# Two-layer metaformer with linear and softmax attention, each followed by routed experts

A Trainium2 kernel in raw Bass, and a series of changes to it. Each change is traced through the code, then its result is given.

The kernel runs two layers over 2048 tokens, an attention block and then a top-two mixture of experts, as five instruction streams ordered only by semaphores. After each attention the tensor and vector engines compute router scores and prefix counts and sort the 4096 token-expert pairs into 32 blocks of 128 slots, which gives the tables `expert`, `token` and `dest`. The gpsimd stream gathers token rows by `token` and later scatters finished blocks to `y_dram` by `dest`. For each item a block of up weights is copied into one of three `w_block` slots; the tensor engine multiplies, the scalar and vector engines apply the activation, and the sums go to `y_acc`. Counters such as `m.w`, `m.up`, `m.h_in` and `m.down` carry one increment per item and guard the filling and the reuse of the rotating slots.

## The inputs

The reference program's inputs, by name, type and shape:

~~~text
x: float32 [8, 128, 16, 16]
L0_conv_w_qkv: float32 [384, 128, 1, 1]
L0_conv_w_dw: float32 [384, 1, 5, 5]
L0_conv_w_pw: float32 [384, 8, 1, 1]
L0_conv_w_proj: float32 [128, 256, 1, 1]
L0_conv_bn_gamma: float32 [128]
L0_conv_bn_beta: float32 [128]
L0_conv_bn_mean: float32 [128]
L0_conv_bn_var: float32 [128]
L0_ffn_gate_w: float32 [8, 128]
L0_ffn_w1: float32 [8, 128, 512]
L0_ffn_b1: float32 [8, 512]
L0_ffn_w2: float32 [8, 512, 128]
L0_ffn_b2: float32 [8, 128]
L1_conv_wq: float32 [128, 128]
L1_conv_bq: float32 [128]
L1_conv_wk: float32 [128, 128]
L1_conv_bk: float32 [128]
L1_conv_wv: float32 [128, 128]
L1_conv_bv: float32 [128]
L1_conv_wo: float32 [128, 128]
L1_conv_bo: float32 [128]
L1_ffn_router_w: float32 [16, 128]
L1_ffn_gate_w: float32 [16, 128, 256]
L1_ffn_up_w: float32 [16, 128, 256]
L1_ffn_down_w: float32 [16, 256, 128]
~~~

## The kernel

This version passes the check below. Parts that the changes do not touch are left out, as marked.

~~~python
from contextlib import ExitStack
import concourse.bass as bass
from concourse import mybir
F32 = mybir.dt.float32
F16 = mybir.dt.float16
I32 = mybir.dt.int32
ALU = mybir.AluOpType
ACT = mybir.ActivationFunctionType
AX = mybir.AxisListType
C = 128
B, HW = 8, 16
S = HW * HW
T = B * S
CH = 512
NCH = T // CH
TT = T // 128
HD = 16
KS = 5
EDGE = KS // 2
G8 = 8
NG = 3 * C // G8
GT = C // G8
NH = C // HD
GU = 4
UPT = GT // GU
ORDER = (1, 2, 0)
UNITS = [(t, v) for t in ORDER for v in range(UPT)]
CWR = 3
STEPS = {3 * n + 1: (0, n) for n in range(B + 3)} | {4 * 2 * UPT + 6 + n: (1, n) for n in range(B + 1)}
MAPS_AHEAD = 4
# ... lines 31 to 33 left out
LN_C_EPS, LN_T_EPS, BN_EPS, DIV_EPS = 1e-6, 1e-5, 1e-5, 1e-15
W1_LOADS = 4
RING = 8
NB = 2 * T // 128
def item_count(experts):
    return NB + experts - 1
NI0, NI1 = item_count(E0), item_count(E1)
def turned_by(n):
    return min(NB, 1 + 3 * n // 2)
ATT_SCALE = float(C) ** -0.5
V_BANKS = (6, 7, 2, 3)
P_BANKS = (3, 6)
MASKED = -1e30
def metaformer(nc, x, w_qkv, w_dw, w_pw, w_proj, bn_gamma, bn_beta, bn_mean, bn_var,
# ... lines 48 to 51 left out
    tok_dram = [nc.dram_tensor(f"tok{r}", (T, C), F32, kind="Internal").ap() for r in range(2)]
    y_dram = [nc.dram_tensor(f"y{r}", (2 * T, C), F32, kind="Internal").ap() for r in range(2)]
    ctx = ExitStack()
    with ctx:
        def sb(name, shape, dt=F32, own=ctx):
            return own.enter_context(nc.sbuf_tensor(name, shape, dt))
        def sem(name):
            return ctx.enter_context(nc.semaphore(name))
        bank = [ctx.enter_context(nc.psum_tensor(f"bank{i}", [128, CH], F32)) for i in range(8)]
# ... lines 61 to 78 left out
        SM = {n: i for i, n in enumerate(
# ... lines 80 to 82 left out
        SMROWS = B1ROW + E0 * M0
        bn = sb("bn", [128, 4])
        def vec(name):
            return wT[:, W_SM, SM[name]:SM[name] + 1]
# ... lines 87 to 222 left out
        def nd_bank(i):
            return 6 + i % 2 if i < B else (6, 7, 3)[(i - B) % 3]
        def conv_send(queue, u, i):
            t, v = UNITS[u]
            g = v * GU + i
            queue.dma_start(heads_agg[t][G8 * g:G8 * (g + 1), :, :, :].rearrange("p x y b -> p x (y b)"),
                            conv_out[:, u % 2, i, :]).then_inc(conv_sent[u % 2], 16)
# ... lines 230 to 240 left out
        def chunk(t, c, n=CH):
            return t[:, c * n:(c + 1) * n]
        @block.sync
        def _(sp):
# ... lines 245 to 247 left out
            def rows_store(r):
                for c in range(NCH):
                    sp.wait_ge(rows_copied, TT * r + 4 * c + 4)
                    sp.dma_start(tok_dram[r][c * CH:(c + 1) * CH, :].rearrange("(t p) c -> p t c", p=128),
                                 chunk(ln_sq, c).rearrange("p (t c) -> p t c", c=C)).then_inc(rows_out[r], 16)
            def y_load(r):
                sp.wait_ge(moe[r].scattered, 16 * NB)
                for c in range(NCH):
                    for k, dst in enumerate((xc, ln_sq)):
                        sp.dma_start(chunk(dst, c).rearrange("p (t c) -> p t c", c=C),
                                     y_dram[r][k * T + c * CH:k * T + (c + 1) * CH, :]
                                     .rearrange("(t p) c -> p t c", p=128)).then_inc(y_in[c], 16)
# ... lines 260 to 263 left out
            for i, v in enumerate((bn_gamma, bn_beta, bn_mean, bn_var, bq, bk, bv, bo)):
                sp.dma_start(wraw[i:i + 1, W_SM, :], v.rearrange("(a n) -> a n", a=1)).then_inc(w_in, 16)
            sp.dma_start(wraw[ROUT0:ROUT0 + E0, W_SM, :], gate_w).then_inc(w_in, 16)
            sp.dma_start(wraw[ROUT1:ROUT1 + E1, W_SM, :], router_w).then_inc(w_in, 16)
            sp.dma_start(wraw[B1ROW:SMROWS, W_SM, :], b1.rearrange("e (k p) -> (e k) p", p=128)).then_inc(w_in, 16)
# ... lines 269 to 285 left out
            sp.dma_start(w_up0[:, :].rearrange("p (e f) -> p e f", e=E0), w1.rearrange("e c f -> c e f"))\
                .then_inc(moe_w[0], 16)
            sp.dma_start(w_down0[:, :].rearrange("p (e h) -> p e h", h=C), w2.rearrange("e (k p) h -> p (e k) h", p=128))\
                .then_inc(moe_w[0], 16)
            sp.wait_ge(x1_ready, NCH)
            sp.dma_start(b2_all[:, :], b2.rearrange("(a e) f -> a (e f)", a=1).broadcast_to([128, E0 * C]))\
                .then_inc(moe_w[0], 16)
            rows_store(0)
            w_up1_v = w_up1[:, :].rearrange("p (e g f) -> p e g f", e=E1, g=2)
            w_down1_v = w_down1[:, :].rearrange("p (e k h) -> p e k h", e=E1, k=2)
            for i in range(W1_LOADS):
                es = slice(i * E1 // W1_LOADS, (i + 1) * E1 // W1_LOADS)
                sp.wait_ge(moe[0].turned, 4 * i + 4)
                sp.dma_start(w_up1_v[:, es, 0, :], gate_ws[es].rearrange("e c f -> c e f")).then_inc(moe_w[1], 16)
                sp.dma_start(w_up1_v[:, es, 1, :], up_ws[es].rearrange("e c f -> c e f")).then_inc(moe_w[1], 16)
                sp.dma_start(w_down1_v[:, es, :, :], down_ws[es].rearrange("e (k p) h -> p e k h", p=128))\
                    .then_inc(moe_w[1], 16)
            y_load(0)
            rows_store(1)
# ... lines 305 to 310 left out
        NLOADS = 1 + 8 + 3 + 4
        @block.gpsimd
        def _(pool):
# ... lines 314 to 345 left out
                               pattern=[[-HD, 128 // HD], [0, HD]], channel_multiplier=1).then_inc(att_consts, 1)
            pool.wait_ge(att_consts, 2)
            pool.affine_select(out=v, in_=v, compare_op=ALU.is_ge, fill=0.0, base=HD - 1,
                               pattern=[[HD, 128 // HD], [0, HD]], channel_multiplier=-1).then_inc(att_consts, 1)
            pool.memset(kvT[:, :, :, 128:129], 1.0).then_inc(kv_ones, 1)
            for e in range(E1):
                pool.memset(rank[:, e:e + 1], float(E1 - e)).then_inc(tables, 1)
            pool.memset(before[:, :], 1.0).then_inc(tables, 1)
            pool.wait_ge(tables, E1 + 1)
            pool.affine_select(out=before[:, :], in_=before[:, :], compare_op=ALU.is_gt, fill=0.0, base=0,
                               pattern=[[1, 128]], channel_multiplier=-1).then_inc(tables, 1)
            def table(out, pattern, base, step):
                pool.iota(out, pattern, base=base, channel_multiplier=step,
                          allow_small_or_imprecise_dtypes=True).then_inc(tables, 1)
            table(place_id[:, :, :], [[1, 128], [0, 2 * TT]], 0, 0)
            table(pair_id[:, 0, :], [[128, TT]], 0, 1)
            table(pair_id[:, 1, :], [[128, TT]], -T, 1)
            table(col_id[:, :], [[0, 1]], 0, 1)
            table(item_id[:, :], [[1, NI1]], 0, 0)
            table(passed[:, :, :], [[128, NI1], [-128, E1 - 1]], 0, 0)
            pool.memset(ones16[:, :], 1.0).then_inc(tables, 1)
            pool.memset(end_cols[:, :, :], 1.0).then_inc(tables, 1)
            pool.wait_ge(tables, E1 + 10)
            pool.affine_select(out=passed[:, :, :], in_=passed[:, :, :], compare_op=ALU.is_ge, fill=1e6,
                               base=NB - 1, pattern=[[-1, NI1], [1, E1 - 1]], channel_multiplier=0).then_inc(tables, 1)
            pool.affine_select(out=end_cols[:, :, :], in_=end_cols[:, :, :], compare_op=ALU.is_gt, fill=0.0,
                               base=TT, pattern=[[-128, 2], [TT, E1]], channel_multiplier=-1).then_inc(tables, 1)
            pool.wait_ge(band_out, 9)
            for u in range(len(UNITS)):
                for i in (0, 2):
                    build_weights(pool, u, i)
            def moe_pool(r, E):
# ... lines 378 to 380 left out
                pool.wait_ge(rows_out[r], 16 * NCH)
                pool.wait_ge(rt_table, 3 * r + 2)
                for j in range(NB):
                    if j >= RING:
                        pool.wait_ge(m.turned, j - RING + 1)
                    pool.indirect_dma_start(
                        out=x_rows[:, j % RING, :], out_offset=None, in_=tok_dram[r],
                        in_offset=bass.IndirectOffsetOnAxis(ap=token[r][:, j:j + 1], axis=0))\
                        .then_inc(m.gathered[j % RING], 16)
                pool.wait_ge(rt_table, 3 * r + 3)
                for s in range(NB):
                    pool.wait_ge(m.y, s + E)
                    pool.indirect_dma_start(
                        out=y_dram[r], in_=y_acc[:, s * C:(s + 1) * C], in_offset=None,
                        out_offset=bass.IndirectOffsetOnAxis(ap=dest[r][:, s:s + 1], axis=0))\
                        .then_inc(m.scattered, 16)
            moe_pool(0, E0)
            moe_pool(1, E1)
        @block.scalar
        def _(act):
            def tile_rows(w):
                return w.rearrange("(h t d) k -> t h d k", t=3, d=HD)
# ... lines 403 to 405 left out
            def load_table(func):
                act.activation(act_scratch[:, :], eps[:, 0:1], func)
            def ln_roots(n, e, between=None):
                load_table(ACT.Sqrt)
                for c in range(NCH):
                    act.wait_ge(ln_cent, NCH * n + c + 1)
                    act.activation(chunk(ln_sq, c), bank[c][:, :], ACT.Square).then_inc(ln_sqd, 1)
                if between:
                    between()
                for c in range(NCH):
                    act.wait_ge(ln_var, NCH * n + c + 1)
                    act.activation(ln_r[:, 0, 4 * c:4 * c + 4], bank[4 + c][:, 0:4], ACT.Sqrt,
                                   bias=eps[:, e:e + 1]).then_inc(ln_root, 1)
            act.wait_ge(norm_consts, 9)
            def turn_dw():
                act.wait_ge(qkv_in, 16 * 5)
                act.activation(dw_row[:, :, :, :].rearrange("g k i c -> g i k c"), dw_raw[:, :, :, :], ACT.Copy)\
                    .then_inc(dw_rows_in, 1)
            ln_roots(0, 0, turn_dw)
            def heads(n, t):
                for c in range(NCH):
                    act.wait_ge(qkv_mm, NCH * n + c + 1)
                    src = bank[c][:, :].rearrange("p (b y x) -> p b y x", b=2, y=HW)
                    def to(m):
                        return m[:, :, :, 2 * c:2 * c + 2].rearrange("p x y b -> p b y x")
                    if t == 0:
                        act.activation(to(q_relu), src, ACT.Relu).then_inc(q_relued, 1)
                    act.activation(to(heads_raw[t]), src, ACT.Copy).then_inc(head_a, 1)
            heads(0, ORDER[0])
            for k in range(9):
                act.wait_ge(band_mm, k + 1)
                if k < 8:
                    act.activation(dw_band[:, :, :, 2 * k:2 * k + 2].rearrange("p k g x -> p x (k g)"),
                                   bank[4 + k % 4][:, 0:2 * KS * NG].rearrange("p (x n) -> p x n", x=2),
                                   ACT.Copy).then_inc(band_out, 1)
                else:
                    act.activation(pw_in[:, :, :].rearrange("p o g -> p (o g)"), bank[4][:, 0:G8 * NG],
                                   ACT.Copy).then_inc(band_out, 1)
            for n in (1, 2):
                heads(n, ORDER[n])
            act.wait_ge(w_ready, 6)
            act.activation(bn[:, 0:1], vec("var"), ACT.Sqrt, bias=eps[:, 2:3]).then_inc(bn_step, 1)
            def kv_copy(h, b):
                i = h * B + b
                act.wait_ge(kv_turned, i + 1)
                if i >= 2:
                    act.wait_ge(kv_mm, i - 1)
                if i == 0:
                    act.wait_ge(kv_ones, 1)
                src = bank[2 + i % 2][:, :].rearrange("p (j q) -> p j q", j=4)
                act.activation(kvT[:, i % 2, 0:2, 0:128], src[:, 0:2, :], ACT.Relu)
                act.activation(kvT[:, i % 2, 2:4, 0:128], src[:, 2:4, :], ACT.Copy).then_inc(kv_copied, 1)
            def att_copy(h, b):
                i = h * B + b
                act.wait_ge(att_turned, i + 1)
                act.activation(att[h][:, b * S:(b + 1) * S].rearrange("p (y x) -> p x y", x=HW),
                               bank[4 + (i + 1) % 2][:, S:2 * S].rearrange("p (x y) -> p x y", x=HW),
                               ACT.Copy).then_inc(att_out, 1)
            for s in range(GU * len(UNITS)):
                if s in STEPS:
                    h, n = STEPS[s]
                    if n < B:
                        kv_copy(h, n)
                    if h == 0 and n >= 3:
                        att_copy(0, n - 3)
                if s % GU == GU - 1:
# ... lines 472 to 475 left out
                    act.activation(conv_out[:, u % 2, :, :], bank[u % 2][:, :].rearrange("p (g n) -> p g n", g=GU),
                                   ACT.Relu if UNITS[u][0] == 0 else ACT.Copy).then_inc(conv_copied, 1)
                    act.wait_ge(conv_copied, u + 1)
                    for i in (0, 2):
# ... lines 480 to 482 left out
            def token_scales(r):
                load_table(ACT.Sqrt)
                for c in (0, 1, None, 2, 3):
                    if c is not None:
                        act.wait_ge(tok_cent, NCH * r + c + 1)
                        act.activation(chunk(ln_sq, c), bank[3][:, :], ACT.Square).then_inc(tok_sqd, 1)
                    if c in (None, 3):
                        h = 0 if c is None else 1
                        act.wait_ge(tok_var, NCH * r + 2 * h + 2)
                        act.activation(tok_std[:, 8 * h:8 * h + 8], bank[3 * h][:, 256 + 8 * h:256 + 8 * h + 8],
                                       ACT.Sqrt, bias=eps[:, 1:2]).then_inc(tok_root, 1)
            def router_exp(r):
                act.wait_ge(rt_diff, r + 1)
                act.activation(rv[:, 3, :], rv[:, 2, :], ACT.Exp).then_inc(rt_exp, 1)
            def token_rows(r):
                for i in range(TT):
                    if i % 4 == 0:
                        act.wait_ge(rows_mm, NCH * r + i // 4 + 1)
                        act.wait_ge(tok_scale, 2 * r + i // 8 + 1)
                    act.activation(ln_sq[:, i * 128:(i + 1) * 128],
                                   bank[4 + i // 4][:, (i % 4) * 128:(i % 4 + 1) * 128], ACT.Copy,
                                   scale=tok_inv[:, i:i + 1]).then_inc(rows_copied, 1)
            def moe_act(r, E, NI):
                m = moe[r]
                if r == 0:
                    act.wait_ge(moe_w[0], 48)
                    act.wait_ge(rt_table, 1)
                load_table((ACT.Gelu_apprx_tanh, ACT.Silu)[r])
                for n in range(NI + 1):
                    if r == 0 and n < NI:
                        e = act.value_load(expert[r][0:1, n:n + 1], min_val=max(0, n - NB + 1), max_val=min(E - 1, n))
                        if n >= 3:
                            act.wait_ge(m.up, n - 2)
                        act.activation(w_block[:, n % 3, :], w_up0[:, bass.ds(e * F0, F0)], ACT.Copy).then_inc(m.w, 1)
                    for k in range(turned_by(n - 1) if n else 0, turned_by(n)):
                        act.wait_ge(m.turned, k + 1)
                        act.activation(x_cols[:, k * 128:(k + 1) * 128], bank[k % 2][:, 0:128], ACT.Copy)\
                            .then_inc(m.x_copied, 1)
                    if n >= 1:
                        j = n - 1
                        if r == 0:
                            act.wait_ge(m.h_in, j + 1)
                            if j >= 2:
                                act.wait_ge(m.down, j - 1)
                            act.activation(h_cols[:, j % 2, :], h_in[:, j % 2, :], ACT.Gelu_apprx_tanh)\
                                .then_inc(m.act, 1)
                        else:
                            act.wait_ge(m.up, j + 1)
                            if j >= 2:
                                act.wait_ge(m.h_in, j - 1)
                            act.activation(h_in[:, j % 2, 0:F1], bank[2 + j % 2][:, 0:F1], ACT.Silu)\
                                .then_inc(m.act, 1)
            def weigh_first(r):
                act.wait_ge(rt_weights, r + 1)
                for i in range(TT):
                    if i % 4 == 0:
                        act.wait_ge(y_in[i // 4], 32 * (r + 1))
                    act.activation(xc[:, i * 128:(i + 1) * 128], xc[:, i * 128:(i + 1) * 128], ACT.Copy,
                                   scale=pair_w[:, 0, i:i + 1]).then_inc(y_weighed, 1)
            token_scales(0)
            token_rows(0)
            router_exp(0)
            moe_act(0, E0, NI0)
            weigh_first(0)
            ln_roots(1, 0)
            load_table(ACT.Exp)
            for c in range(NCH):
                for j, (dst, b) in enumerate(((sq_q, "bq"), (sq_k, "bk"))):
                    act.wait_ge(sq_qk_mm, 2 * c + j + 1)
                    act.activation(chunk(dst, c), bank[4 * j + c % 2][:, :], ACT.Identity,
                                   bias=vec(b)).then_inc(sq_qk_out, 1)
            for i in range(B + 2):
                if i < B:
                    st = sq_st[:, i % 3, :, :]
                    act.wait_ge(sq_max, i + 1)
                    act.activation(st[:, 1, :], st[:, 0, :], ACT.Copy, scale=-ATT_SCALE).then_inc(sq_nmax, 1)
                    act.wait_ge(sq_nmax, i + 1)
                    if i >= 3:
                        act.wait_ge(sq_norm, 2 * (i - 2))
                    for j in range(2):
                        act.activation(sq_p[:, i % 3, j, :], bank[i % 3][:, j * S:(j + 1) * S], ACT.Exp,
                                       bias=st[:, 1, j:j + 1], scale=ATT_SCALE,
                                       accum_out=st[:, 2, j:j + 1]).then_inc(sq_exp, 1)
                if i >= 2:
                    k = i - 2
                    act.wait_ge(sq_turned, k + 1)
                    if k >= 2:
                        act.wait_ge(sq_mm, k - 1)
                    act.activation(sq_pT[:, k % 2, :, :],
                                   bank[P_BANKS[k % 2]][:, :].rearrange("p (m n) -> p m n", m=2),
                                   ACT.Copy).then_inc(sq_copied, 1)
            token_scales(1)
            token_rows(1)
            router_exp(1)
            moe_act(1, E1, NI1)
            weigh_first(1)
        @block.vector
        def _(dve):
            def ln_scale(n, between=None):
                for c in range(NCH):
                    dve.wait_ge(ln_sqd, NCH * n + c + 1)
                    dve.tensor_copy(chunk(xc, c), bank[c][:, :]).then_inc(ln_kept, 1)
                for c in range(NCH + 1):
                    if c == 2 and between:
                        between()
                    if c < NCH:
                        g = NCH * n + c
                        std, inv = (ln_r[:, i, 4 * c:4 * c + 4] for i in range(2))
                        dve.wait_ge(ln_root, g + 1)
                        dve.reciprocal(inv, std).then_inc(ln_inv, 1)
# ... lines 593 to 605 left out
            def conv_weights():
                dve.wait_ge(w_turned, 1)
                dve.tensor_copy(wT[:, W_Q:W_V + 1, :], bank[0][:, 0:3 * 128].rearrange("p (j q) -> p j q", q=128))\
                    .then_inc(w_ready, 1)
                dve.wait_ge(dw_zero, 1)
                dve.tensor_copy(dw_t[0:G8 * KS, :, :].rearrange("p k g -> p (k g)"), bank[1][0:G8 * KS, 0:KS * NG])\
                    .then_inc(w_ready, 1)
                dve.tensor_copy(pw_t[:, :, :].rearrange("p o g -> p (o g)"), bank[2][0:G8, 0:G8 * NG])\
                    .then_inc(w_ready, 1)
# ... lines 615 to 621 left out
            def mask(h, b):
                i = h * B + b
                dve.wait_ge(kv_mm, i + 1)
                if h == 1:
                    dve.wait_ge(nd_mm, b + 1)
                kv = bank[4 + i % 2]
                dve.tensor_tensor(kvm[:, b, 0:128], kv[:, 0:128], blk16[:, :], ALU.mult)
                dve.tensor_scalar(kvm[:, b, 128:128 + NH], blk16[:, 0:128:HD], kv[:, 128:129], None,
                                  ALU.mult).then_inc(kv_masked, 1)
# ... lines 631 to 650 left out
            for s in range(GU * len(UNITS)):
                if s == 2:
                    dve.wait_ge(router_mm, 1)
                    dve.tensor_copy(router_c[:, :], bank[7][:, 0:E0 + E1]).then_inc(router_out, 1)
                if s % 2 == 1 and s // GU + CWR - 1 < len(UNITS):
                    build_weights(dve, s // GU + CWR - 1, s % GU)
# ... lines 657 to 672 left out
            for n in range(B + 4):
                if n >= 5 and n % 2 == 1:
                    c = (n - 5) // 2
                    dve.wait_ge(proj_mm, c + 1)
# ... lines 677 to 683 left out
            def step(ins):
                n_rt[0] += 1
                ins.then_inc(rt_chain, 1)
                dve.wait_ge(rt_chain, n_rt[0])
            def token_inverse(r, h):
                dve.wait_ge(tok_root, 2 * r + h + 1)
                dve.reciprocal(tok_inv[:, 8 * h:8 * h + 8], tok_std[:, 8 * h:8 * h + 8]).then_inc(tok_scale, 1)
            def router(r, E):
# ... lines 692 to 696 left out
                def per_e(v):
                    return v.unsqueeze(2).broadcast_to([128, TT, E])
                rk = rank[:, 0:E].unsqueeze(1).broadcast_to([128, TT, E])
                dve.wait_ge(rt_mm, NCH * (r + 1))
                if r == 0:
                    dve.wait_ge(tables, 12 + E1)
                for src, top, oh in ((lg, m1, oh1), (l2, m2, oh2)):
                    step(dve.tensor_reduce(top, src, AX.X, ALU.max))
                    step(dve.tensor_tensor(eq, src, per_e(top), ALU.is_equal))
                    step(dve.tensor_tensor(sc, eq, rk, ALU.mult))
                    step(dve.tensor_reduce(mx, sc, AX.X, ALU.max))
                    step(dve.tensor_tensor(oh, sc, per_e(mx), ALU.is_equal))
                    if oh is oh1:
                        step(dve.scalar_tensor_tensor(out=l2, in0=oh1, scalar=MASKED, in1=lg,
                                                      op0=ALU.mult, op1=ALU.add))
                dve.tensor_tensor(chosen[:, 0:E, :].rearrange("p e t -> p t e"), oh1, oh2, ALU.add).then_inc(rt_mask, 1)
                step(dve.tensor_tensor(d, m2, m1, ALU.subtract))
                nh = TT * E // 128
                dve.wait_ge(rt_totals, r + 1)
                dve.tensor_copy(tiles_in[:, 0:nh, :], bank[0][:, 0:nh * 128].rearrange("p (h q) -> p h q", h=nh))\
                    .then_inc(rt_tiles_in, 1)
                token_inverse(r, 0)
                dve.wait_ge(rt_prefix, r + 1)
                step(dve.tensor_copy(ends[:, 0:E], bank[1][:, 256:256 + E]))
                slot = bank[1][:, 0:TT * E].rearrange("p (e t) -> p t e", e=E)
                for k, oh in enumerate((oh1, oh2)):
                    dve.tensor_tensor(oh, oh, slot, ALU.mult).then_inc(rt_chain, 1)
                    n_rt[0] += 1
                dve.wait_ge(rt_chain, n_rt[0])
                step(dve.tensor_reduce(slot_f[:, :, :], hots[:, :, :, 0:E], AX.X, ALU.add))
                step(dve.tensor_copy(slot_i[:, 0, :, :], slot_f[:, :, :]))
                step(dve.tensor_scalar(slot_i[:, 1, :, :], slot_i[:, 0, :, :], 127, None, ALU.bitwise_and))
                step(dve.tensor_scalar(slot_i[:, 2, :, :], slot_i[:, 0, :, :], 7, None, ALU.arith_shift_right))
                step(dve.tensor_copy(place[:, :, :, :], slot_i[:, 1:3, :, :]))
                def pairs(t, n):
                    return t.rearrange("p k t -> p (k t)").unsqueeze(1).broadcast_to([128, n, 2 * TT])
                step(dve.tensor_tensor(block_hot[:, 0:NB, :], place_id[:, 0:NB, :], pairs(place[:, 1, :, :], NB),
                                       ALU.is_equal))
                dve.tensor_tensor(block_val[:, 0:NB, :], block_hot[:, 0:NB, :], pairs(pair_id[:, :, :], NB),
                                  ALU.mult).then_inc(rt_value, 1)
                for k in range(2):
# ... lines 738 to 744 left out
                NI = item_count(E)
                gone = beyond[:, 0:NI, 0:E - 1]
                e_f, b_f, first, count, mask = (item[:, i, 0:NI] for i in range(5))
                end_at = ends[:, 0:E - 1].unsqueeze(1).broadcast_to([128, NI, E - 1])
                step(dve.tensor_tensor(gone, end_at, passed[:, 0:NI, 0:E - 1], ALU.is_lt))
                step(dve.tensor_reduce(e_f, gone, AX.X, ALU.add))
                dve.tensor_copy(expert[r][:, :], item[0:1, 0, 0:NI]).then_inc(rt_table, 1)
                dve.wait_ge(rt_inverse, r + 1)
                s = bank[2][:, 0:NB]
                step(dve.tensor_copy(place_of[:, :], s))
                dve.tensor_scalar(token[r][:, :], place_of[:, :], T - 1, None, ALU.bitwise_and).then_inc(rt_table, 1)
                dve.tensor_scalar(dest[r][:, :], place_of[:, :], 2 * T - 1, None, ALU.bitwise_and).then_inc(rt_table, 1)
            def item_masks(r, E):
                NI = item_count(E)
                gone = beyond[:, 0:NI, 0:E - 1]
                e_f, b_f, first, count, mask = (item[:, i, 0:NI] for i in range(5))
                end_at = ends[:, 0:E - 1].unsqueeze(1).broadcast_to([128, NI, E - 1])
                step(dve.tensor_tensor(b_f, item_id[:, 0:NI], e_f, ALU.subtract))
                step(dve.tensor_scalar(first, b_f, 128.0, col_id[:, :], ALU.mult, ALU.add))
                step(dve.tensor_tensor(gone, end_at, first.unsqueeze(2).broadcast_to([128, NI, E - 1]), ALU.is_le))
                step(dve.tensor_reduce(count, gone, AX.X, ALU.add))
                step(dve.tensor_tensor(mask, count, e_f, ALU.is_equal))
            def pair_weights(r):
                ex, sm = rv[:, 3, :], rv[:, 5, :]
                dve.wait_ge(rt_exp, r + 1)
                step(dve.tensor_scalar(sm, ex, 1.0, None, ALU.add))
                step(dve.reciprocal(pair_w[:, 0, :], sm))
                dve.tensor_tensor(pair_w[:, 1, :], ex, pair_w[:, 0, :], ALU.mult).then_inc(rt_weights, 1)
            def moe_vector(r, E, NI, w_up):
                m = moe[r]
                UP = (F0, 2 * F1)[r]
                dve.wait_ge(moe_w[r], 16 * (3, 3 * W1_LOADS)[r])
                e = {}
                dve.wait_ge(acc_zero, r + 1)
                for n in range(NI + 3):
                    if n == 2:
                        item_masks(r, E)
                    if n == 5:
                        pair_weights(r)
                    if n < NI:
                        j = n
                        e[j] = dve.value_load(expert[r][0:1, j:j + 1], min_val=max(0, j - NB + 1), max_val=min(E - 1, j))
                        if j >= 3 and r == 1:
                            dve.wait_ge(m.up, j - 2)
                        if r == 1:
                            dve.tensor_copy(w_block[:, j % 3, :], w_up[:, bass.ds(e[j] * UP, UP)]).then_inc(m.w, 1)
                    if 0 <= n - 1 < NI:
                        j = n - 1
                        if r == 0:
                            dve.wait_ge(m.up, j + 1)
                            if j >= 2:
                                dve.wait_ge(m.act, j - 1)
                            dve.tensor_tensor(h_in[:, j % 2, :].rearrange("p (k s) -> p k s", k=M0),
                                              bank[2 + j % 2][:, :].rearrange("p (k s) -> p k s", k=M0),
                                              wT[:, W_SM, bass.ds(e[j] * M0 + B1ROW, M0)].unsqueeze(2)
                                              .broadcast_to([128, M0, 128]), ALU.add).then_inc(m.h_in, 1)
                        else:
                            dve.wait_ge(m.act, j + 1)
                            if j >= 2:
                                dve.wait_ge(m.down, j - 1)
                            dve.tensor_tensor(h_cols[:, j % 2, 0:F1], h_in[:, j % 2, 0:F1],
                                              bank[2 + j % 2][:, F1:2 * F1], ALU.mult).then_inc(m.h_in, 1)
                    if n >= 3:
                        j = n - 3
                        ej = e.pop(j)
                        mask = item[:, 4, j:j + 1]
                        acc = y_acc[:, bass.ds((j - ej) * C, C)]
                        dve.wait_ge(m.down, j + 1)
                        if j >= 1:
                            dve.wait_ge(m.y, j)
                        if r == 0:
                            part = y_part[:, j % 2, :]
                            dve.tensor_tensor(part, bank[6 + j % 2][:, 0:C], b2_all[:, bass.ds(ej * C, C)], ALU.add)\
                                .then_inc(m.part, 1)
                            dve.wait_ge(m.part, j + 1)
# ... lines 820 to 823 left out
            def moe_sum(r):
                dve.wait_ge(rt_weights, r + 1)
                for c in range(NCH + 1):
                    for i in range(4 * c, min(4 * c + 4, TT)):
                        rows = slice(i * 128, (i + 1) * 128)
                        dve.wait_ge(y_weighed, TT * r + i + 1)
# ... lines 830 to 843 left out
            for i in range(B + 6):
                if i < B:
                    dve.wait_ge(sq_s, i + 1)
                    dve.tensor_reduce(sq_st[:, i % 3, 0, :], bank[i % 3][:, :].rearrange("p (j m) -> p j m", j=2),
                                      AX.X, ALU.max).then_inc(sq_max, 1)
                if 1 <= i <= B:
                    k = i - 1
# ... lines 851 to 873 left out
        def _(pe):
            pe.wait_ge(norm_consts, 9)
            def keep_clock(b, n):
                for _ in range(n):
                    pe.matmul(bank[b][:, :], ident[:, :], ones[:, :].unsqueeze(1).broadcast_to([128, 4, 128]),
                              start=True, stop=True)
            def layer_norm(n, ready, before=None, between=None, after=None):
# ... lines 881 to 887 left out
                LAG = 2
# ... lines 889 to 920 left out
            def head(n, c):
                if n == 0:
                    pe.wait_ge(w_ready, 3)
                else:
                    pe.wait_ge(head_a, NCH * (n - 1) + c + 1)
                pe.matmul(bank[c][:, :], wT[:, W_Q + ORDER[n], :], chunk(xn, c), start=True, stop=True)\
                    .then_inc(qkv_mm, 1)
# ... lines 928 to 950 left out
            def turn_kv(h, b):
                i = h * B + b
                if i >= 2:
                    pe.wait_ge(kv_copied, i - 1)
                for j in range(4):
                    kv = (heads_raw, heads_agg)[h][1 + j // 2]
                    mm = pe.transpose(bank[2 + i % 2][:, j * 128:(j + 1) * 128],
                                      kv[:, (j % 2) * 8:(j % 2) * 8 + 8, :, b], ident[:, :])
                mm.then_inc(kv_turned, 1)
            def kv_product(h, b):
# ... lines 961 to 964 left out
                if i >= 3:
                    pe.wait_ge(att_out, min(i - 2, B))
                for j in range(2):
                    mm = pe.matmul(bank[4 + i % 2][:, 0:129], kvT[:, i % 2, j, 0:128],
# ... lines 969 to 983 left out
            def turn_rows(h, b):
                i = h * B + b
                pe.wait_ge(att_div, i + 1)
                pe.wait_ge(kv_masked, min(i + 2, (h + 1) * B))
                if i >= 2:
                    pe.wait_ge(att_out, i - 1)
                for j in range(2):
                    mm = pe.transpose(bank[4 + (i + 1) % 2][:, S + j * 128:S + (j + 1) * 128],
                                      att_rows[:, i % 2, j, :], ident[:, :])
                mm.then_inc(att_turned, 1)
# ... lines 994 to 1031 left out
            for n in range(B + 3):
                if n < B:
                    num_den(1, n)
                if 2 <= n < B + 2:
                    turn_rows(1, n - 2)
                if n >= 4 and n % 2 == 0:
                    c = (n - 4) // 2
                    pe.wait_ge(att_out, B + 2 * c + 2)
# ... lines 1040 to 1044 left out
            def token_norm(r, ready, E):
                row = (0, E0)[r]
                def cent(c):
                    if c >= 1:
                        pe.wait_ge(tok_sqd, NCH * r + c)
                    pe.matmul(bank[3][:, :], center[:, :], chunk(xs, c), start=True, stop=True).then_inc(tok_cent, 1)
                def rows(c):
                    for i in range(4):
                        mm = pe.matmul(bank[4 + c][:, i * 128:(i + 1) * 128],
                                       xs[:, (4 * c + i) * 128:(4 * c + i + 1) * 128], center[:, :],
                                       start=True, stop=True)
                    mm.then_inc(rows_mm, 1)
                def var(c):
                    pe.wait_ge(tok_sqd, NCH * r + (c + 1, NCH)[c // 2])
                    for i in range(4 * c, 4 * c + 4):
                        mm = pe.matmul(bank[3 * (c // 2)][:, 256 + i:257 + i], ln_sq[:, i * 128:(i + 1) * 128], mean_w[:, :],
                                       start=True, stop=True)
                    mm.then_inc(tok_var, 1)
                for c in range(NCH):
                    pe.wait_ge(*ready(c))
                    for i in range(4 * c, 4 * c + 4):
                        mm = pe.matmul(bank[0][:, i * E:(i + 1) * E], xs[:, i * 128:(i + 1) * 128],
                                       router_c[:, row:row + E], start=True, stop=True)
                    mm.then_inc(rt_mm, 1)
                for c in (0, 1):
                    cent(c)
                    rows(c)
                slots(r, E, (lambda: (var(0), var(1), cent(2), rows(2), cent(3), rows(3), var(2), var(3))))
            def slots(r, E, between):
                nh = TT * E // 128
                pe.wait_ge(rt_mask, r + 1)
                for h in range(nh):
                    mm = pe.matmul(bank[0][:, h * 128:(h + 1) * 128],
                                   chosen[:, 8 * h:8 * h + 8, :].rearrange("p e t -> p (e t)"), ones16[:, :],
                                   start=True, stop=True)
                mm.then_inc(rt_totals, 1)
                pe.matmul(bank[1][:, 0:TT * E], before[:, :], chosen[:, 0:E, :].rearrange("p e t -> p (e t)"),
                          start=True, stop=False)
                pe.wait_ge(rt_tiles_in, r + 1)
                for g in range(nh):
                    for h in range(g + 1):
                        pe.matmul(bank[1][:, g * 128:(g + 1) * 128], tiles_in[:, h, :],
                                  (before if g == h else ones16)[:, :], start=False, stop=(h == nh - 1))
                for h in range(nh):
                    mm = pe.matmul(bank[1][:, 256:256 + E], tiles_in[:, h, :], end_cols[:, h, 0:E],
                                   start=(h == 0), stop=(h == nh - 1))
                mm.then_inc(rt_prefix, 1)
                between()
                pe.wait_ge(tok_root, 2 * r + 1)
                pe.wait_ge(rt_value, r + 1)
                for i in range(2 * TT):
                    if i % TT == 0:
                        pe.wait_ge(rt_place, 2 * r + i // TT + 1)
                    mm = pe.matmul(bank[2][:, 0:NB], place_hot[:, :, i], block_val[:, 0:NB, i],
                                   start=(i == 0), stop=(i == 2 * TT - 1))
                mm.then_inc(rt_inverse, 1)
                keep_clock(0, 2)
            def moe_tensor(r, E, NI, w_down):
                m = moe[r]
                K = (M0, 2)[r]
                UP = (F0, 2 * F1)[r]
                pe.wait_ge(rt_table, 3 * (r + 1))
                pe.wait_ge(moe_w[r], 16 * (3, 3 * W1_LOADS)[r])
                pe.wait_ge(rows_copied, TT * (r + 1))
                e = {}
                for n in range(NI + 3):
                    if 0 <= n - 1 < NI:
                        j = n - 1
                        e[j] = pe.value_load(expert[r][0:1, j:j + 1], min_val=max(0, j - NB + 1), max_val=min(E - 1, j))
                        pe.wait_ge(m.w, j + 1)
                        pe.wait_ge(m.x_copied, min(j + 1, NB))
                        if j >= 2:
                            pe.wait_ge(m.h_in, j - 1)
                        for i in range(UP // 128):
                            mm = pe.matmul(bank[2 + j % 2][:, i * 128:(i + 1) * 128],
                                           w_block[:, j % 3, i * 128:(i + 1) * 128],
                                           x_cols[:, bass.ds((j - e[j]) * 128, 128)],
                                           start=True, stop=True)
                        mm.then_inc(m.up, 1)
                    for k in range(turned_by(n - 1) if n else 0, turned_by(n)):
                        pe.wait_ge(m.gathered[k % RING], 16 * (k // RING) + 16)
# ... lines 1126 to 1139 left out
            def y_columns(r):
                def turn(c):
                    if c == 0 and r == 0:
                        pe.wait_ge(y_in[0], 32)
                        keep_clock(7, 2)
                    pe.wait_ge(y_added, TT * r + 4 * c + 4)
                    for i in range(4):
                        mm = pe.transpose(bank[c][:, i * 128:(i + 1) * 128],
                                          xc[:, (4 * c + i) * 128:(4 * c + i + 1) * 128], ident[:, :])
                    mm.then_inc(y_turned, 1)
                return turn
            token_norm(0, lambda c: (x1_ready, c + 1), E0)
            moe_tensor(0, E0, NI0, w_down0)
            def queries_keys(c):
                for j in range(2):
                    if c >= 2:
                        pe.wait_ge(sq_qk_out, 2 * (c - 2) + j + 1)
                    pe.matmul(bank[4 * j + c % 2][:, :], wT[:, W_AQ + j, :], chunk(xn, c),
                              start=True, stop=True).then_inc(sq_qk_mm, 1)
# ... lines 1159 to 1177 left out
            def turn_p(b):
                pe.wait_ge(sq_norm, 2 * (b + 1))
                if b >= 2:
                    pe.wait_ge(sq_copied, b - 1)
                for j in range(2):
                    for m in range(2):
                        mm = pe.transpose(bank[P_BANKS[b % 2]][:, m * S + j * 128:m * S + (j + 1) * 128],
                                          sq_pn[:, b % 2, j, m * 128:(m + 1) * 128], ident[:, :])
                mm.then_inc(sq_turned, 1)
            def weigh_v(b):
                pe.wait_ge(sq_copied, b + 1)
                if b == 0:
                    pe.wait_ge(sq_v_out, 4)
                if b >= 2:
                    pe.wait_ge(sq_out, b - 1)
                for m in range(2):
                    mm = pe.matmul(bank[4 + b % 2][:, 0:S], sq_vT[:, 2 * b + m, :], sq_pT[:, b % 2, m, :],
                                   start=(m == 0), stop=(m == 1))
                mm.then_inc(sq_mm, 1)
# ... lines 1197 to 1215 left out
_INS = ['x', 'L0_conv_w_qkv', 'L0_conv_w_dw', 'L0_conv_w_pw', 'L0_conv_w_proj', 'L0_conv_bn_gamma',
# ... lines 1217 to 1220 left out
def kernel(**inputs):
# ... lines 1222 to 1227 left out
    for name in _INS:
        a = _np.ascontiguousarray(inputs[name])
        arrays[f"in_{name}_dram"] = a
        args.append(nc.dram_tensor(f"in_{name}_dram", a.shape, _mybir.dt.from_np(a.dtype), kind="ExternalInput").ap())
    args.append(nc.dram_tensor("out_dram", (B, C, HW, HW), F32, kind="ExternalOutput").ap())
# ... lines 1233 to 1236 left out
~~~

## The check

Each version is built for the chip and then run in the instruction-level simulator with its race detector on. The run must end, and the outputs must be finite and agree with the reference within bounds. A version can fail by a data race (a PSUM bank conflict among them), a semaphore race, a deadlock, NaN or inf, wrong values, a read of memory that it has not written, or a refusal by the build. The simulator fills memory that was never written with NaN and refuses most reads of bytes that still belong to an earlier tile.

## Change 1, to the kernel above

~~~diff
--- before.py
+++ after.py
@@ -502,18 +502,10 @@
                     act.activation(ln_sq[:, i * 128:(i + 1) * 128],
                                    bank[4 + i // 4][:, (i % 4) * 128:(i % 4 + 1) * 128], ACT.Copy,
                                    scale=tok_inv[:, i:i + 1]).then_inc(rows_copied, 1)
-            def moe_act(r, E, NI):
+            def moe_act(r, NI):
                 m = moe[r]
-                if r == 0:
-                    act.wait_ge(moe_w[0], 48)
-                    act.wait_ge(rt_table, 1)
                 load_table((ACT.Gelu_apprx_tanh, ACT.Silu)[r])
                 for n in range(NI + 1):
-                    if r == 0 and n < NI:
-                        e = act.value_load(expert[r][0:1, n:n + 1], min_val=max(0, n - NB + 1), max_val=min(E - 1, n))
-                        if n >= 3:
-                            act.wait_ge(m.up, n - 2)
-                        act.activation(w_block[:, n % 3, :], w_up0[:, bass.ds(e * F0, F0)], ACT.Copy).then_inc(m.w, 1)
                     for k in range(turned_by(n - 1) if n else 0, turned_by(n)):
                         act.wait_ge(m.turned, k + 1)
                         act.activation(x_cols[:, k * 128:(k + 1) * 128], bank[k % 2][:, 0:128], ACT.Copy)\
@@ -542,7 +534,7 @@
             token_scales(0)
             token_rows(0)
             router_exp(0)
-            moe_act(0, E0, NI0)
+            moe_act(0, NI0)
             weigh_first(0)
             ln_roots(1, 0)
             load_table(ACT.Exp)
@@ -574,7 +566,7 @@
             token_scales(1)
             token_rows(1)
             router_exp(1)
-            moe_act(1, E1, NI1)
+            moe_act(1, NI1)
             weigh_first(1)
         @block.vector
         def _(dve):
@@ -713,7 +705,7 @@
                 step(dve.tensor_tensor(d, m2, m1, ALU.subtract))
                 nh = TT * E // 128
                 dve.wait_ge(rt_totals, r + 1)
-                dve.tensor_copy(tiles_in[:, 0:nh, :], bank[0][:, 0:nh * 128].rearrange("p (h q) -> p h q", h=nh))\
+                dve.tensor_copy(tiles_in[:, 0:nh, :], bank[1][:, 256:256 + nh * 128].rearrange("p (h q) -> p h q", h=nh))\
                     .then_inc(rt_tiles_in, 1)
                 token_inverse(r, 0)
                 dve.wait_ge(rt_prefix, r + 1)
@@ -784,10 +776,9 @@
                     if n < NI:
                         j = n
                         e[j] = dve.value_load(expert[r][0:1, j:j + 1], min_val=max(0, j - NB + 1), max_val=min(E - 1, j))
-                        if j >= 3 and r == 1:
+                        if j >= 3:
                             dve.wait_ge(m.up, j - 2)
-                        if r == 1:
-                            dve.tensor_copy(w_block[:, j % 3, :], w_up[:, bass.ds(e[j] * UP, UP)]).then_inc(m.w, 1)
+                        dve.tensor_copy(w_block[:, j % 3, :], w_up[:, bass.ds(e[j] * UP, UP)]).then_inc(m.w, 1)
                     if 0 <= n - 1 < NI:
                         j = n - 1
                         if r == 0:
~~~

The copy of each item's layer 0 weights into `w_block` moves from `moe_act` to `moe_vector`, and `router` now fills `tiles_in` from `bank[1]`, columns 256 onward. Two things are to be checked: whether each `w_block` slot is rewritten only after the up products that read it are done, and whether the columns copied into `tiles_in` hold the totals that `rt_totals` announces.

From `j = 3` the vector engine runs `dve.wait_ge(m.up, j - 2)` before it copies into slot `j % 3`. The tensor engine raises `m.up` once per item, on the last up product, and the Trainium skill's page "TensorE: Matmul & The Clock Gate" states that matmuls complete in program order. A count of `j - 2` means items 0 to `j - 3` are done, and item `j - 3` held the slot before. This place holds.

In `slots` the matmuls that end in `mm.then_inc(rt_totals, 1)` write `bank[0][:, h * 128:(h + 1) * 128]`. The next matmul writes `bank[1][:, 0:TT * E]`, and the tensor engine waits for `rt_tiles_in` only after it. The changed copy starts on `rt_totals`, raised before that matmul, and reads `bank[1]` on the same 128 partitions, so nothing orders that read against that write. The skill's page "PSUM — Partial Sum Buffer" counts this as a collision even at disjoint columns. Those columns also never received the totals, but wrong values show only downstream of the copy; the collision is at the copy itself.

Verdict: it fails with a data race.

Result: the version failed with a data race.

~~~text
PsumBankConflict: PSUM bank conflict (core 0): DVE READ(bank1) and the earlier PE WRITE(bank1) both use PSUM bank 1, partitions 0-31, and nothing orders them: the earlier instruction is PE instruction #514 and engine DVE is only synchronized with PE instructions through #513. Two engines may not access one 2048-byte PSUM bank within the same 32-partition quadrant at the same time, reads included and whether or not their bytes overlap (here partitions 0-127 on PE and 0-127 on DVE): the bank is one single-ported RAM per partition and the hardware does not arbitrate. On trn2 the NEFF runs to completion and NRT reports TRAINIUM_NC_ERROR_TYPE_PSUM_COLLISION (NRT_EXEC_COMPLETED_WITH_ERR, code 1004), a colliding read can return corrupted data and a colliding Activation or DVE write is mostly dropped; measured for every pairing of a PE write, an Activation read or write and a DVE read or write in one block, clean across quadrants and across banks. Order the two with a semaphore wait, or put them on different banks. (neuron-cc's scheduler fences such pairs, in a pass concourse does not run; Tile serializes the accesses to each PSUM bank.)
[cut]
~~~

## Change 2, to the kernel above

~~~diff
--- before.py
+++ after.py
@@ -502,18 +502,10 @@
                     act.activation(ln_sq[:, i * 128:(i + 1) * 128],
                                    bank[4 + i // 4][:, (i % 4) * 128:(i % 4 + 1) * 128], ACT.Copy,
                                    scale=tok_inv[:, i:i + 1]).then_inc(rows_copied, 1)
-            def moe_act(r, E, NI):
+            def moe_act(r, NI):
                 m = moe[r]
-                if r == 0:
-                    act.wait_ge(moe_w[0], 48)
-                    act.wait_ge(rt_table, 1)
                 load_table((ACT.Gelu_apprx_tanh, ACT.Silu)[r])
                 for n in range(NI + 1):
-                    if r == 0 and n < NI:
-                        e = act.value_load(expert[r][0:1, n:n + 1], min_val=max(0, n - NB + 1), max_val=min(E - 1, n))
-                        if n >= 3:
-                            act.wait_ge(m.up, n - 2)
-                        act.activation(w_block[:, n % 3, :], w_up0[:, bass.ds(e * F0, F0)], ACT.Copy).then_inc(m.w, 1)
                     for k in range(turned_by(n - 1) if n else 0, turned_by(n)):
                         act.wait_ge(m.turned, k + 1)
                         act.activation(x_cols[:, k * 128:(k + 1) * 128], bank[k % 2][:, 0:128], ACT.Copy)\
@@ -542,7 +534,7 @@
             token_scales(0)
             token_rows(0)
             router_exp(0)
-            moe_act(0, E0, NI0)
+            moe_act(0, NI0)
             weigh_first(0)
             ln_roots(1, 0)
             load_table(ACT.Exp)
@@ -574,7 +566,7 @@
             token_scales(1)
             token_rows(1)
             router_exp(1)
-            moe_act(1, E1, NI1)
+            moe_act(1, NI1)
             weigh_first(1)
         @block.vector
         def _(dve):
@@ -784,10 +776,9 @@
                     if n < NI:
                         j = n
                         e[j] = dve.value_load(expert[r][0:1, j:j + 1], min_val=max(0, j - NB + 1), max_val=min(E - 1, j))
-                        if j >= 3 and r == 1:
+                        if j >= 3:
                             dve.wait_ge(m.up, j - 2)
-                        if r == 1:
-                            dve.tensor_copy(w_block[:, j % 3, :], w_up[:, bass.ds(e[j] * UP, UP)]).then_inc(m.w, 1)
+                        dve.tensor_copy(w_block[:, j % 3, :], w_up[:, bass.ds(e[j] * UP, UP)]).then_inc(m.w, 1)
                     if 0 <= n - 1 < NI:
                         j = n - 1
                         if r == 0:
@@ -1074,7 +1065,7 @@
                 nh = TT * E // 128
                 pe.wait_ge(rt_mask, r + 1)
                 for h in range(nh):
-                    mm = pe.matmul(bank[0][:, h * 128:(h + 1) * 128],
+                    mm = pe.matmul(bank[1][:, 256 + h * 128:256 + (h + 1) * 128],
                                    chosen[:, 8 * h:8 * h + 8, :].rearrange("p e t -> p (e t)"), ones16[:, :],
                                    start=True, stop=True)
                 mm.then_inc(rt_totals, 1)
~~~

The copy of each item's layer 0 weights into `w_block` moves from `moe_act` to `moe_vector`, and `slots` now writes its totals to `bank[1]`, columns 256 onward. Two things are to be checked: whether `router` fills `tiles_in` from the columns where `slots` leaves the totals, and whether `moe_vector` reads `w_up0` and `expert[0]` only after both are complete.

`slots` leaves the totals in `bank[1]` from column 256, while `router` still copies `bank[0][:, 0:nh * 128]`. Those `TT * E` columns are the ones `token_norm` filled with router scores, `bank[0][:, i * E:(i + 1) * E]` for 16 tiles. `tiles_in` therefore holds signed scores where a pair count per expert and tile belongs.

`moe_w[0]` gets 16 from each of `w1`, `w2` and `b2`, and the wait for 48 covers all three. `expert[0]` is copied ahead of `step(dve.tensor_copy(place_of[:, :], s))` on a strict FIFO queue, so that step's wait covers it too. This place holds.

The slots in `bank[1]` add prefix sums over `tiles_in` to the counts within each tile. Built from scores, they do not spread 4096 pairs one each over 32 blocks of 128. A slot that no pair reaches sums to 0 in `bank[2]`, so its `dest` is row 0. Each scatter waits on `pool.wait_ge(m.y, s + E)`, never on `m.scattered`; they need distinct rows. Scatters of different blocks now write the same row of `y_dram[0]` with no order between them.

Verdict: it fails with a data race.

Result: the version failed with a data race.

~~~text
RaceCondition: Single-core race (core 0)
WRITE(y0) without proper synchronization with prior op WRITE(y0) that updates m0_scattered to 16, but this WRITE only waited on m0_scattered >= 0. Both are SDMA packets (numbered per (queue, engine) ring, over the whole run, in the order their producers registered them): prior is packets on SWDGE queue 0 (qPoolDynamic) engines 5,6,7,8,9,10,11,12,13,14,15 (#32 on engine 0); current is packets on SWDGE queue 0 (qPoolDynamic) engines 0,1,2,3,4,5,6,7,8,9,10,11,12,13,14,15 (#33 on engine 0): the two DMAs spray these bytes over their engines differently (or the simulator does not know which engine m [cut]
[cut]
~~~

## Change 3, to the kernel above

~~~diff
--- before.py
+++ after.py
@@ -358,8 +358,8 @@
                 pool.iota(out, pattern, base=base, channel_multiplier=step,
                           allow_small_or_imprecise_dtypes=True).then_inc(tables, 1)
             table(place_id[:, :, :], [[1, 128], [0, 2 * TT]], 0, 0)
-            table(pair_id[:, 0, :], [[128, TT]], 0, 1)
-            table(pair_id[:, 1, :], [[128, TT]], -T, 1)
+            table(pair_id[:, 0, :], [[128, TT]], 1, 1)
+            table(pair_id[:, 1, :], [[-128, TT]], -1, -1)
             table(col_id[:, :], [[0, 1]], 0, 1)
             table(item_id[:, :], [[1, NI1]], 0, 0)
             table(passed[:, :, :], [[128, NI1], [-128, E1 - 1]], 0, 0)
@@ -502,18 +502,10 @@
                     act.activation(ln_sq[:, i * 128:(i + 1) * 128],
                                    bank[4 + i // 4][:, (i % 4) * 128:(i % 4 + 1) * 128], ACT.Copy,
                                    scale=tok_inv[:, i:i + 1]).then_inc(rows_copied, 1)
-            def moe_act(r, E, NI):
+            def moe_act(r, NI):
                 m = moe[r]
-                if r == 0:
-                    act.wait_ge(moe_w[0], 48)
-                    act.wait_ge(rt_table, 1)
                 load_table((ACT.Gelu_apprx_tanh, ACT.Silu)[r])
                 for n in range(NI + 1):
-                    if r == 0 and n < NI:
-                        e = act.value_load(expert[r][0:1, n:n + 1], min_val=max(0, n - NB + 1), max_val=min(E - 1, n))
-                        if n >= 3:
-                            act.wait_ge(m.up, n - 2)
-                        act.activation(w_block[:, n % 3, :], w_up0[:, bass.ds(e * F0, F0)], ACT.Copy).then_inc(m.w, 1)
                     for k in range(turned_by(n - 1) if n else 0, turned_by(n)):
                         act.wait_ge(m.turned, k + 1)
                         act.activation(x_cols[:, k * 128:(k + 1) * 128], bank[k % 2][:, 0:128], ACT.Copy)\
@@ -542,7 +534,7 @@
             token_scales(0)
             token_rows(0)
             router_exp(0)
-            moe_act(0, E0, NI0)
+            moe_act(0, NI0)
             weigh_first(0)
             ln_roots(1, 0)
             load_table(ACT.Exp)
@@ -574,7 +566,7 @@
             token_scales(1)
             token_rows(1)
             router_exp(1)
-            moe_act(1, E1, NI1)
+            moe_act(1, NI1)
             weigh_first(1)
         @block.vector
         def _(dve):
@@ -784,10 +776,9 @@
                     if n < NI:
                         j = n
                         e[j] = dve.value_load(expert[r][0:1, j:j + 1], min_val=max(0, j - NB + 1), max_val=min(E - 1, j))
-                        if j >= 3 and r == 1:
+                        if j >= 3:
                             dve.wait_ge(m.up, j - 2)
-                        if r == 1:
-                            dve.tensor_copy(w_block[:, j % 3, :], w_up[:, bass.ds(e[j] * UP, UP)]).then_inc(m.w, 1)
+                        dve.tensor_copy(w_block[:, j % 3, :], w_up[:, bass.ds(e[j] * UP, UP)]).then_inc(m.w, 1)
                     if 0 <= n - 1 < NI:
                         j = n - 1
                         if r == 0:
~~~

Both halves of `pair_id` get new iota bases and the second a negated slope, and the layer 0 copy into `w_block` moves from `moe_act` to `moe_vector`. Two things are to be checked: whether masking `place_of` with `T - 1` and `2 * T - 1` yields each pair's token and its own `y_dram` row, and whether `m.w` reaches `j + 1` only once item `j`'s block is written.

Let x = 128t + p be a token, 0 to 2047. `pair_id[:, 0, :]` is now x + 1 and `pair_id[:, 1, :]` is -x - 1. Masked with `T - 1` = 2047 they give tokens (x + 1) mod 2048 and 2047 - x, not x. Masked with `2 * T - 1` = 4095 they give rows x + 1 and 4095 - x, so 1 to 2048 and 2048 to 4095. For x = 2047 both pairs get row 2048, and row 0 gets none. This place fails.

`m.w` is raised only by the vector engine's copies, one per item in FIFO order, so `j + 1` does mean item `j` is written.

Token 2047 is last in tile and partition order, so its two pairs end the slot runs of two different experts, at least a whole run apart, so in different blocks unless that run is under 128 slots. Their scatters wait on `m.y`, never on `m.scattered`. Two DMAs write row 2048 of `y_dram[0]` unordered. The unwritten row 0 surfaces later, in `y_load`, behind all 32 scatters.

Verdict: it fails with a data race.

Result: the version failed with a data race.

~~~text
RaceCondition: Single-core race (core 0)
WRITE(y0) without proper synchronization with prior op WRITE(y0) that updates m0_scattered to 304, but this WRITE only waited on m0_scattered >= 0. Both are SDMA packets (numbered per (queue, engine) ring, over the whole run, in the order their producers registered them): prior is packet #50 on SWDGE queue 0 (qPoolDynamic) engine 7; current is packet #63 on SWDGE queue 0 (qPoolDynamic) engine 15: different SDMA engines of one queue, and nothing but a waited semaphore orders packets across engines. Remedy: wait the earlier DMA's semaphore before issuing the later one, or keep every packet of on [cut]
[cut]
~~~

## Change 4, to the kernel above

~~~diff
--- before.py
+++ after.py
@@ -502,18 +502,10 @@
                     act.activation(ln_sq[:, i * 128:(i + 1) * 128],
                                    bank[4 + i // 4][:, (i % 4) * 128:(i % 4 + 1) * 128], ACT.Copy,
                                    scale=tok_inv[:, i:i + 1]).then_inc(rows_copied, 1)
-            def moe_act(r, E, NI):
+            def moe_act(r, NI):
                 m = moe[r]
-                if r == 0:
-                    act.wait_ge(moe_w[0], 48)
-                    act.wait_ge(rt_table, 1)
                 load_table((ACT.Gelu_apprx_tanh, ACT.Silu)[r])
                 for n in range(NI + 1):
-                    if r == 0 and n < NI:
-                        e = act.value_load(expert[r][0:1, n:n + 1], min_val=max(0, n - NB + 1), max_val=min(E - 1, n))
-                        if n >= 3:
-                            act.wait_ge(m.up, n - 2)
-                        act.activation(w_block[:, n % 3, :], w_up0[:, bass.ds(e * F0, F0)], ACT.Copy).then_inc(m.w, 1)
                     for k in range(turned_by(n - 1) if n else 0, turned_by(n)):
                         act.wait_ge(m.turned, k + 1)
                         act.activation(x_cols[:, k * 128:(k + 1) * 128], bank[k % 2][:, 0:128], ACT.Copy)\
@@ -542,7 +534,7 @@
             token_scales(0)
             token_rows(0)
             router_exp(0)
-            moe_act(0, E0, NI0)
+            moe_act(0, NI0)
             weigh_first(0)
             ln_roots(1, 0)
             load_table(ACT.Exp)
@@ -574,7 +566,7 @@
             token_scales(1)
             token_rows(1)
             router_exp(1)
-            moe_act(1, E1, NI1)
+            moe_act(1, NI1)
             weigh_first(1)
         @block.vector
         def _(dve):
@@ -784,10 +776,9 @@
                     if n < NI:
                         j = n
                         e[j] = dve.value_load(expert[r][0:1, j:j + 1], min_val=max(0, j - NB + 1), max_val=min(E - 1, j))
-                        if j >= 3 and r == 1:
+                        if j >= 3:
                             dve.wait_ge(m.up, j - 2)
-                        if r == 1:
-                            dve.tensor_copy(w_block[:, j % 3, :], w_up[:, bass.ds(e[j] * UP, UP)]).then_inc(m.w, 1)
+                        dve.tensor_copy(w_block[:, j % 3, :], w_up[:, bass.ds(e[j] * UP, UP)]).then_inc(m.w, 1)
                     if 0 <= n - 1 < NI:
                         j = n - 1
                         if r == 0:
~~~

The copy of each item's layer 0 weights from `w_up0` into `w_block` moves from `moe_act` to `moe_vector`, and the waits that guarded it in `moe_act` go. Two things are to be checked: whether the waits in `moe_vector` order the copy after the loads of `w_up0` and the up products of item `j - 3`, and whether what remains in `moe_act` is still ordered without the removed waits.

`moe_vector` begins with `dve.wait_ge(moe_w[r], 16 * (3, 3 * W1_LOADS)[r])`, 48 in layer 0. The loads of `w1`, `w2` and `b2` add 16 each, so 48 means that `w_up0` has landed. From `j = 3` the copy also follows `dve.wait_ge(m.up, j - 2)`. Each item's last up product adds 1, and matmuls complete in program order (the Trainium skill, "TensorE: Matmul & The Clock Gate"), so item `j - 3`, the previous user of slot `j % 3`, has been read. The copy raises `m.w`, and the tensor engine waits for `j + 1`.

In `moe_act` the removed waits guarded the reads of `expert[r]` and `w_up0` and the writes of `w_block`, which left with them. Each copy into `x_cols` still waits for `m.turned` at `k + 1` and has its own 128 columns. The Gelu waits for `m.h_in` at `j + 1` and, from `j = 2`, for `m.down` at `j - 1`, which frees its `h_cols` slot. No circle arises: item `j`'s up product needs `h_in` of item `j - 2`, written in trip `j - 1`, before the copy in trip `j`.

Verdict: it passes the check.

Result: the version passed the check.

## Change 5, to the kernel above

~~~diff
--- before.py
+++ after.py
@@ -784,10 +784,9 @@
                     if n < NI:
                         j = n
                         e[j] = dve.value_load(expert[r][0:1, j:j + 1], min_val=max(0, j - NB + 1), max_val=min(E - 1, j))
-                        if j >= 3 and r == 1:
+                        if j >= 3:
                             dve.wait_ge(m.up, j - 2)
-                        if r == 1:
-                            dve.tensor_copy(w_block[:, j % 3, :], w_up[:, bass.ds(e[j] * UP, UP)]).then_inc(m.w, 1)
+                        dve.tensor_copy(w_block[:, j % 3, :], w_up[:, bass.ds(e[j] * UP, UP)]).then_inc(m.w, 1)
                     if 0 <= n - 1 < NI:
                         j = n - 1
                         if r == 0:
~~~

In `moe_vector`, the copy into `w_block`, its increment of `m.w` and its wait on `m.up` now run in both layers, while `moe_act` is unchanged. Two things are to be checked: whether all writes to a `w_block` slot in layer 0 are ordered against each other and against the matmuls that read it, and whether `m.w` at `j + 1` means that item `j`'s block is complete.

In layer 0 `moe_act` writes `w_block[:, n % 3, :]` for every item, and `moe_vector` now writes `w_block[:, j % 3, :]` for every item as well. For item 0 both write slot 0. The vector engine enters its loop after waits on `moe_w[0]` and `acc_zero`; the scalar engine after waits on `moe_w[0]` and on `rt_table` at 1, which the router raised before the loop. Each copy raises only `m.w`, and neither engine waits on `m.w`. The wait on `m.up` begins at `j = 3` and speaks of matmuls, not of the other copy. The two writes of slot 0 therefore have no order in either direction.

The second place falls as well. `m.w` now gets two increments per item, while the tensor engine waits for `j + 1`. Item 3 waits for 4, which the two copies each of items 0 and 1 supply, so its matmuls may start before slot 0 holds its weights. That is where a chip can be harmed, since both item 0 copies carry equal bytes. The unordered writes of slot 0 come earlier, with the first trip.

Verdict: it fails with a data race.

Result: the version failed with a data race.

~~~text
RaceCondition: Single-core race (core 0)
WRITE(w_block) without proper synchronization with prior op WRITE(w_block) which is Activation instruction #149, but this WRITE is only synchronized with Activation instructions through #130.
Prior Instruction I-1142 : ACT Activation out=[dt.float32@w_block_set:[[1536, 128], [1, 512]]] in=[dt.float32@w_up0_set:[[4096, 128], [1, 512]], 0, 1, 0] func=ActivationFunctionType.Copy  update:S[m0_w]++1
Current Instruction I-2700 : DVE TensorCopy out=[dt.float32@w_block_set:[[1536, 128], [1, 512]]] in=[dt.float32@w_up0_set:[[4096, 128], [1, 512]]]  update:S[m0_w]++1
~~~
